# A change to a kernel

A Trainium2 kernel in raw Bass. Each change is traced through the code before it is run; then its result is given, and at the end why.

## The inputs

From the reference program:

~~~python
kernel_name = 'mk_macaron_d1_jaxref_r8_5af665'
~~~

The reference program's inputs, by name, type and shape:

~~~text
L0_attn_x: float32 [4, 512, 128]
L0_attn_Wq: float32 [128, 128]
L0_attn_bq: float32 [128]
L0_attn_Wk: float32 [128, 128]
L0_attn_bk: float32 [128]
L0_attn_Wv: float32 [128, 128]
L0_attn_bv: float32 [128]
L0_attn_Wp: float32 [128, 128]
L0_attn_bp: float32 [128]
L0_attn_Wo: float32 [128, 128]
L0_attn_bo: float32 [128]
L0_attn_u: float32 [1, 16, 1, 8]
L0_attn_v: float32 [1, 16, 1, 8]
L0_ffn_ln1_g: float32 [128]
L0_ffn_ln1_b: float32 [128]
L0_ffn_w1: float32 [512, 128]
L0_ffn_b1: float32 [512]
L0_ffn_ln2_g: float32 [512]
L0_ffn_ln2_b: float32 [512]
L0_ffn_w2: float32 [128, 512]
L0_ffn_b2: float32 [128]
~~~

## The kernel

This version passes the check below. Parts that the changes do not touch are left out, as marked.

~~~python
from contextlib import ExitStack
import numpy as np
import concourse.bass as bass
from concourse import mybir
F32 = mybir.dt.float32
F16 = mybir.dt.float16
U32 = mybir.dt.uint32
ALU = mybir.AluOpType
ACT = mybir.ActivationFunctionType
AX = mybir.AxisListType
B, S, D = 4, 512, 128
H, HP = 16, 8
HID = 512
NT = B * S // 128
HC = HID // 128
NI = 8
NQ = S // 4 // NI
NG = S // NI
KB = S // 32
EPS = 1e-5
SCALE = float(HP) ** -0.5
NP = NQ // 2
ZW = 2 * S - NI
ZB0 = S - NI + 2
STEPS = (27, 22)
TURN_STEPS = ({1: 1, 4: 2, 8: 3}, {0: 1, 3: 2, 6: 3})
XHAT1_STEPS = {12: 0, 16: 1, 19: 2, 22: 3}
TURN1_STEPS = {14: 0, 18: 1, 20: 2, 23: 3}
QK_STEPS = {17: 0, 20: 1, 22: 2, 24: 3}
QK_BANKS = ((0, 1), (0, 1), (4, 5), (0, 1))
VW = S + S // NI
LOADS_FIRST = 6
LOADS = 16
def macaron_kernel(nc, ins, out):
    x_d, w12_d, vectors_d, rows_d, wqkv_d, wo_d, wp_emb_d, ident_d = ins
    qs_dram = nc.dram_tensor("qs_scratch", (D, 2, 3, B * S), F16, kind="Internal").ap()
    qc_dram = nc.dram_tensor("qc_scratch", (D, 4, B * S), F16, kind="Internal").ap()
    kc_dram = nc.dram_tensor("kc_scratch", (D, 4, B, S), F16, kind="Internal").ap()
    z_dram = nc.dram_tensor("z_scratch", (D, 2, 3, 2 * S), F16, kind="Internal").ap()
    at_dram = nc.dram_tensor("attn_scratch", (H, HP, 16, 128), F32, kind="Internal").ap()
    with ExitStack() as ctx:
        def sb(name, shape, dt=F32):
            return ctx.enter_context(nc.sbuf_tensor(name, shape, dt))
        def sem(name):
            return ctx.enter_context(nc.semaphore(name))
        x = sb("x", [128, NT, D])
        xT = sb("xT", [128, B * S])
        xh = sb("xh", [128, 4, D])
        ident = sb("ident", [128, 128])
        ones = sb("ones", [128, 128])
        w1T = sb("w1T", [128, HID], F16)
        w2c = sb("w2c", [128, HC, D + 1])
        mean16 = sb("mean16", [128, 1], F16)
        half_const = sb("half_const", [128, D])
        rows = sb("rows", [128, 3, D])
        wo_sb = sb("wo_sb", [128, D])
        vectors = sb("vectors", [128, 19])
        cols = sb("cols", [128, 32])
        minus_half = sb("minus_half", [128, 8])
        stat = sb("stat", [128, 4, 6])
        mv = sb("mv", [128, NT, 2])
        rs = sb("rs", [128, NT])
        gmean = sb("gmean", [128, NT])
# ... lines 64 to 73 left out
        v_rep = sb("v_rep", [128, B * KB, D])
        v_diag = sb("v_diag", [128, 2, B * KB, 4, HP])
        sqsum = sb("sqsum", [128, 512])
        o_sb = sb("o_sb", [128, 2, 128])
        pairs = [ctx.enter_context(nc.psum_tensor(f"pair{i}", [128, 2, 512], F32)) for i in range(4)]
        ps = [pairs[i // 2][:, i % 2, :] for i in range(8)]
        pTf = pT[:, :, :, :].rearrange("p a q s -> p (a q s)")
        wq_sb, wk_sb, wv_sb, wp_sb = (pTf[:, 128 * n:128 * n + 128] for n in range(4))
# ... lines 82 to 86 left out
        half = pTf[:, 4096:8192].bitcast(F16).rearrange("p (a n) -> p a n", a=4)
        uh, ul, kh, kl = (half[:, n, :] for n in range(4))
        vl = pTf[:, 8192:8192 + B * VW // 2].bitcast(F16).rearrange("p (b n) -> p b n", b=B)
        vh = pTf[:, 14336:14336 + B * VW // 2].bitcast(F16).rearrange("p (b n) -> p b n", b=B)
        k_full = pTf[:, 9344:9344 + S]
        zs = pTf[:, 10240:12288].bitcast(F16).rearrange("p (a n) -> p a n", a=4)
        v_sb = pTf[:, 12288:14336].rearrange("p (t n) -> p t n", t=NT)
        w1_sb = pTf[:, 14336:14848].rearrange("p (c n) -> p c n", c=HC)
        w2_sb = pTf[:, 14848:15360]
        tern = pTf[:, 15360:16384].rearrange("p (a n) -> p a n", a=2)
        tmp_t = pTf[:, 4096:5120].rearrange("p (a n) -> p a n", a=2)
        vrf = v_rep[:, :, :].rearrange("p a n -> p (a n)")
        xT_high, xT_low = (vrf[:, n:n + 1024].bitcast(F16) for n in (0, 1024))
# ... lines 100 to 102 left out
        attnT = xT[:, :]
        rec = pTf[:, 2048:2304]
        rec_tokens = pTf[:, 2560:3584].rearrange("p (a n) -> p a n", a=2)
        recx = pTf[:, 4096:6144].rearrange("p (q h e) -> p q h e", q=NQ, h=H)
        g1c, lb1c, bqc, uc, vc, bkc, bpc = (vectors[:, n:n + 1] for n in range(7))
        g2c, lb2c, b1c = (vectors[:, n:n + HC] for n in (7, 11, 15))
        b2_row, bo_row, bv_row = (rows[:, n, :] for n in range(3))
        quc, qvc = cols[:, 0:1], cols[:, 1:2]
        wsum, wclip, wscale, wstep = (cols[:, n:n + 2] for n in (2, 4, 6, 8))
        half_step = cols[:, 10:11]
        gelu_b1 = cols[:, 12:12 + HC]
        pivot_sum = cols[:, 16:17]
        minus_pivot = cols[:, 17:18]
        x_in = [sem(f"x_in{b}") for b in range(B)]
        w_in = sem("w_in")
        vectors_in = sem("vectors_in")
        rows_in = sem("rows_in")
# ... lines 120 to 122 left out
        wo_in = sem("wo_in")
# ... lines 124 to 146 left out
        ff = [{n: sem(f"{n}{f}") for n in ("hid", "gelu", "squared", "sq_summed", "sq_split", "sq_mean",
                                          "gmean", "gmean_sq", "gvar", "gvar_eps", "grstd", "ffn",
                                          "x_const", "x_new")}
              for f in range(2)]
# ... lines 151 to 156 left out
        v_mm = sem("v_mm")
        q_high = sem("q_high")
        q_split = sem("q_split")
        v_extended = sem("v_extended")
        k_high = sem("k_high")
        k_split = sem("k_split")
        k_split_last = sem("k_split_last")
        v_ready = sem("v_ready")
        v_rep_in = sem("v_rep_in")
        z_out = sem("z_out")
        u_out = [sem(f"u_out{b}") for b in range(B)]
        k_out = sem("k_out")
        q_out = sem("q_out")
        staged = [sem("staged_even"), sem("staged_odd")]
        staged_first = sem("staged_first")
        v_diag_ready = sem("v_diag_ready")
        v_diag_zero = sem("v_diag_zero")
# ... lines 174 to 188 left out
        x_bo = sem("x_bo")
        x_attn = sem("x_attn")
        out_done = sem("out_done")
        def x_made(eng, f, t):
            if f == 0:
                eng.wait_ge(x_in[t // 4], 16)
            elif f == 1:
                eng.wait_ge(ff[0]["x_new"], t + 1)
            else:
                eng.wait_ge(x_attn, t // 4 + 1)
        block = ctx.enter_context(nc.Block())
        def sums(m):
            g, c = divmod(m, HC)
            return (HC - 1) * g + max(c, 1)
        def moments(g):
            return pairs[1 + g % 2]
        def out_tile(t):
            return moments(t // 4)[:, t % 4 // 2, t % 2 * (D + 1):(t % 2 + 1) * (D + 1)]
        def score_pair(n):
            return pairs[(0, 1, 3)[n % 3]]
        def slot_before(h, n):
            return h * NP + (n - 2) if n >= 3 else h * NP + ((6, 7, 5)[n] + 1 - NP)
        SQ0 = 2 * (D + 1) + 2
        def ln_bank(f, g):
            return 6 + g % 2
        def by_row(n, dst, src):
            if n == 0:
                return (dst.rearrange("p (j i g) -> p j i g", j=4, i=NI),
                        src.rearrange("p (j g i) -> p j i g", j=4, i=NI))
            return dst.rearrange("p (i g) -> p i g", i=NI), src.rearrange("p (g i) -> p i g", i=NI)
        def stage_content(eng, h, par, b, done):
            c_rows = qc_dram.rearrange("(h p) t n -> h (p t) n", p=HP)[h]
            dst = stage_c[32 * b:32 * b + 32, par, :].rearrange("r (j b m) -> r j b m", j=4, b=B)[:, :, b]
            src = c_rows[:, b * S:(b + 1) * S].rearrange("r (j m) -> r j m", j=4)
            eng.dma_start(dst, src).then_inc(done, 16)
        def stage_keys(eng, h, par, done):
            k_rows = kc_dram.rearrange("(h p) t b n -> h b (p t) n", p=HP)[h]
            eng.dma_start(stage_k[:, par, :], k_rows).then_inc(done, 16)
        def stage_queries(eng, h, par, done, rows_i=range(NI)):
            q_rows = qs_dram.rearrange("(h p) t k n -> h (p t) k n", p=HP)[h]
            for ii in rows_i:
                i = NI - 1 - ii
                src = q_rows.rearrange("r k (b m) -> r (k b) m", b=B)[:, :, i * NG:(i + 1) * NG]
                dst = stage_q[16 * ii:16 * ii + 16, par, :, :].rearrange(
                    "r k (b m) -> r (k b) m", b=B)[:, :, i * NG:(i + 1) * NG]
                eng.dma_start(dst, src).then_inc(done, 16)
        def rep_ap(view, dims):
            return bass.AP(view.tensor, view.offset, [list(view.ap[0])] + [list(d) for d in dims])
        @block.sync
        def _(sp):
# ... lines 239 to 247 left out
            def stage_pos(h, par):
                z_rows = z_dram.rearrange("(h p) t k n -> h (p t) k n", p=HP)[h]
                for kind, lo, hi in ((0, 0, ZW), (1, 0, S), (2, ZB0, ZW)):
                    zr = z_rows[:, kind, :]
                    src = bass.AP(zr.tensor, zr.offset + lo, [[1, NI]] + [list(zr.ap[0])] + [[1, hi - lo]])
                    sp.dma_start(stage_z[:, par, kind, lo:hi], src).then_inc(staged[par], 16)
# ... lines 254 to 256 left out
            for b in range(B):
                c = slice(b * S, (b + 1) * S)
                sp.wait_ge(q_split, 2 * b + 1)
                sp.dma_start(qs_dram[:, :, 1, c], rep_ap(vh[:, b, :], [(0, 2), (1, S)])).then_inc(q_out, 16)
                sp.wait_ge(v_extended, 2 * b + 2)
                sp.dma_start(qs_dram[:, :, 0, c], rep_ap(vl[:, b, :], [(NG, 2), (1, S)])).then_inc(q_out, 16)
                sp.dma_start(qs_dram[:, :, 2, c], rep_ap(vh[:, b, NG:], [(0, 2), (1, S)])).then_inc(q_out, 16)
                sp.wait_ge(q_split, 2 * b + 2)
                for t, src in ((0, uh), (2, ul)):
                    sp.dma_start(qc_dram[:, t:t + 2, c], rep_ap(src[:, c], [(0, 2), (1, S)]))\
                        .then_inc(u_out[b], 16)
                if b < B - 1:
                    sp.wait_ge(k_split, b + 1)
                else:
                    sp.wait_ge(k_split_last, 1)
                for t in (0, 2):
                    sp.dma_start(kc_dram[:, t:t + 2, b, :], rep_ap(kh[:, c], [(B * S, 2), (1, S)]))\
                        .then_inc(k_out, 16)
            sp.wait_ge(q_out, 16 * 3 * B)
            sp.wait_ge(stage_zero, 8)
            stage_queries(sp, 0, 0, staged[0], range(NI - 2))
            sp.wait_ge(k_out, 32 * B)
            stage_keys(sp, 0, 0, staged[0])
            sp.wait_ge(ff[0]["x_new"], NT)
            sp.wait_ge(v_ready, B)
            vr = v_rep[:, :, :].rearrange("p (t k) n -> p t k n", k=4)
            for quad in range(4):
                for kq in range(4):
                    sp.dma_start(vr[32 * quad:32 * quad + 32, :, kq, :],
                                 v_sb[32 * kq:32 * kq + 32, :, :]).then_inc(v_rep_in, 16)
            for b in range(B):
                sp.wait_ge(u_out[b], 32)
                stage_content(sp, 1, 1, b, staged[1])
            stage_keys(sp, 1, 1, staged[1])
            stage_queries(sp, 1, 1, staged[1])
            def stage(h, par):
                stage_pos(h, par)
                for b in range(B):
                    stage_content(sp, h, par, b, staged[par])
                stage_keys(sp, h, par, staged[par])
                stage_queries(sp, h, par, staged[par])
            sp.wait_ge(scores_ready, NP)
            stage(2, 0)
            def send_o(h, par):
                sp.wait_ge(o_ready, h + 1)
                sp.dma_start(at_dram[h].rearrange("p j n -> j p n"),
                             o_sb[:, par, :]).then_inc(o_out[par], 16)
# ... lines 304 to 311 left out
            def read_o(h):
                sp.dma_start(attnT[HP * h:HP * h + HP, :], at_dram[h]).then_inc(attn_in, 16)
# ... lines 314 to 329 left out
        def _(pool):
# ... lines 331 to 340 left out
            def ln_rstd(f, g, groups=1):
                s = ln[f]
                tiles = slice(4 * g, 4 * (g + groups))
                var, r = mv[:, tiles, 1], rs[:, tiles]
                pool.wait_ge(s["mean"], tiles.stop)
                m, a = (1.0, EPS) if f == 1 else (1 + EPS, EPS * EPS)
                nc.gpsimd.tensor_scalar(r, var, m, a, ALU.mult, ALU.add).then_inc(s["rstd0_"], groups)
                pool.wait_ge(s["rstd0_"], g + groups)
                nc.gpsimd.tensor_tensor(r, r, minus_half[:, 0:4 * groups], ALU.pow).then_inc(s["rstd"], groups)
            def ln_low(f, g):
                s = ln[f]
                c = slice(g * 512, (g + 1) * 512)
                pool.wait_ge(s["xT"], 2 * g + 2)
                nc.gpsimd.tensor_tensor(xT_low[:, c], xT[:, c], xT_high[:, c], ALU.subtract)\
                    .then_inc(s["xT_low"], 1)
            def ffn(f):
                s = ff[f]
                for n in range(STEPS[f]):
                    if n in TURN_STEPS[f] and (f == 0 or n):
                        ln_low(2 * f, TURN_STEPS[f][n])
                    if n in (1, 3) and f == 0:
                        ln_rstd(2 * f, (1, 3).index(n) + 2)
                    g = (n - 2) // 4
                    if n % 4 == 2 and g < B:
                        pool.wait_ge(ln[2 * f]["xhat"], 4 * g + 4)
                        if n == 2 and f == 0:
                            pool.wait_ge(const_ready, 1)
                        part = x[:, 4 * g:4 * g + 4, :]
                        nc.gpsimd.tensor_tensor(part, part, rep_ap(half_const[:, :], [(0, 4), (1, D)]), ALU.add)\
                            .then_inc(s["x_const"], 1)
                    g = (n - 8) // 4
                    if n % 4 == 0 and 0 <= g < B:
                        r, v = grs[:, 4 * g:4 * g + 4], gvar[:, 4 * g:4 * g + 4]
                        pool.wait_ge(s["gvar"], g + 1)
                        nc.gpsimd.tensor_scalar(r, v, 0.0, EPS, ALU.max, ALU.add).then_inc(s["gvar_eps"], 1)
                        pool.wait_ge(s["gvar_eps"], g + 1)
                        nc.gpsimd.tensor_tensor(r, r, minus_half[:, 0:4], ALU.pow).then_inc(s["grstd"], 1)
                    if f == 1:
                        continue
                    if n % 4 == 1 and 0 <= (n - 9) // 4 < B:
                        ln_rstd(1, (n - 9) // 4)
                    if n - 1 in QK_STEPS:
                        b = QK_STEPS[n - 1]
                        pool.wait_ge(q_split, 2 * b + 1)
                        nc.gpsimd.tensor_copy(vl[:, b, S:VW], vl[:, b, 1:NG + 1]).then_inc(v_extended, 1)
                        nc.gpsimd.tensor_copy(vh[:, b, S:VW], vh[:, b, 1:NG + 1]).then_inc(v_extended, 1)
                        if b < B - 1:
                            c = slice(b * S, (b + 1) * S)
                            pool.wait_ge(k_high, 2 * b + 2)
                            nc.gpsimd.tensor_tensor(kl[:, c], k_full, kh[:, c], ALU.subtract).then_inc(k_split, 1)
                    if n in (22, 24, 26):
                        b = (22, 24, 26).index(n)
                        pool.wait_ge(u_out[b], 32)
                        stage_content(pool, 0, 0, b, staged_first)
            ln_rstd(0, 0)
            ln_low(0, 0)
            ln_rstd(0, 1)
            ffn(0)
            pool.wait_ge(q_out, 16 * 3 * B)
            pool.wait_ge(stage_zero, 8)
            stage_queries(pool, 0, 0, staged_first, range(NI - 2, NI))
            pool.wait_ge(u_out[B - 1], 32)
            stage_content(pool, 0, 0, B - 1, staged_first)
            def spread_v(h, par):
                for quad in range(4):
                    q = slice(32 * quad, 32 * quad + 32)
                    pool.wait_ge(v_diag_ready, h * 4 + quad)
                    nc.gpsimd.tensor_copy(v_diag[q, par, :, quad, :],
                                          v_rep[q, :, bass.ds(h * HP, HP)]).then_inc(v_diag_ready, 1)
            nc.gpsimd.memset(v_diag[:, 1, :, :, :], 0.0).then_inc(v_diag_zero, 1)
            pool.wait_ge(v_diag_zero, 2)
            pool.wait_ge(v_rep_in, 16 * 16)
            spread_v(1, 1)
            pool.wait_ge(v_diag_ready, 8)
            for g in range(B):
                part = x[:, 4 * g:4 * g + 4, :]
                nc.gpsimd.tensor_tensor(part, part, rep_ap(bo_row, [(0, 4), (1, D)]), ALU.add)\
                    .then_inc(x_bo, 1)
            pool.wait_ge(x_bo, B)
            with pool.Fori(0, (H - 2) // 2) as it:
                for k in range(2):
                    pool.wait_ge(av_ready, it * 2 + (k + 1))
                    spread_v(it * 2 + (2 + k), k)
            pool.wait_ge(v_diag_ready, 4 * H)
            for b in (1, 3):
                c = slice(b * S, (b + 1) * S)
                pool.wait_ge(attn_in, 16 * H)
                pool.wait_ge(rec_out, 4 * (b // 2 + 1))
                nc.gpsimd.tensor_tensor(attnT[:, c], attnT[:, c], rec_tokens[:, b // 2, :], ALU.mult)\
                    .then_inc(attn_scaled_odd, 1)
# ... lines 431 to 437 left out
        @block.scalar
        def _(act):
            act.dma_start(pTf[:, 14336:15360], w12_d).then_inc(w_in, 16)
            act.dma_start(ident[:, :], ident_d).then_inc(ident_in, 16)
            act.dma_start(vectors[:, :], vectors_d).then_inc(vectors_in, 16)
            act.dma_start(rows[:, :, :].rearrange("p a n -> p (a n)"),
                          bass.AP(rows_d.tensor, rows_d.offset, [[0, 128], [1, 3 * D]])).then_inc(rows_in, 16)
            def ln_evac(f, g):
                s = ln[f]
                act.wait_ge(s["turned"], 4 * g + 4)
                c = slice(g * 512, (g + 1) * 512)
                src = ps[ln_bank(f, g)]
                if f == 1:
                    nc.scalar.activation(xT[:, c], src, ACT.Copy).then_inc(s["xT"], 1)
                else:
                    nc.scalar.activation(xT_high[:, c], src, ACT.Identity, scale=g1c, bias=lb1c)\
                        .then_inc(s["xT"], 1)
                    nc.scalar.activation(xT[:, c], src, ACT.Identity, scale=g1c, bias=lb1c)\
                        .then_inc(s["xT"], 1)
            def q_high_halves(b):
                if b == 0:
                    act.wait_ge(bias_cols_ready, 2)
                act.wait_ge(q_mm, b + 1)
                for n, (hi, bias) in enumerate(((vh[:, b, 0:S], qvc), (uh[:, b * S:(b + 1) * S], quc))):
                    dst, src = by_row(1 - n, hi, ps[QK_BANKS[b][0]])
                    nc.scalar.activation(dst, src, ACT.Identity, bias=bias).then_inc(q_high, 1)
            def k_high_half(b):
                act.wait_ge(k_mm, b + 1)
                nc.scalar.activation(kh[:, b * S:(b + 1) * S], ps[QK_BANKS[b][1]], ACT.Identity, bias=bkc).then_inc(k_high, 1)
                if b < B - 1:
                    if b:
                        act.wait_ge(k_split, b)
                    nc.scalar.activation(k_full, ps[QK_BANKS[b][1]], ACT.Identity, bias=bkc).then_inc(k_high, 1)
            def ffn(f):
                s = ff[f]
                for n in range(STEPS[f]):
                    g, c = divmod(n, HC)
                    if n < NT:
                        act.wait_ge(s["hid"], n + 1)
                        if g >= 2:
                            act.wait_ge(s["ffn"], 4 * (g - 1))
                        nc.scalar.activation(ge[:, n % 8, :], ps[n % 2], ACT.Gelu, scale=wstep[:, 0:1],
                                             bias=b1c[:, c:c + 1]).then_inc(s["gelu"], 1)
                    if n in TURN_STEPS[f]:
                        ln_evac(2 * f, TURN_STEPS[f][n])
                    m = n - 1
                    if 0 <= m < NT:
                        act.wait_ge(s["gelu"], m + 1)
                        if m == 0 and f == 0:
                            act.wait_ge(pivot_ready, 1)
                        if m >= 3:
                            act.wait_ge(s["sq_summed"], sums(m - 3))
                        nc.scalar.activation(sq[:, m % 3, :], ge[:, m % 8, :], ACT.Square,
                                             bias=minus_pivot).then_inc(s["squared"], 1)
                    if f == 1:
                        continue
                    if n == 5:
                        act.wait_ge(pos_mm, 1)
                        nc.scalar.activation(pf, ps[5], ACT.Identity, bias=bpc).then_inc(pos_f, 1)
                    if n in TURN1_STEPS:
                        ln_evac(1, TURN1_STEPS[n])
                    if n - 1 in QK_STEPS:
                        q_high_halves(QK_STEPS[n - 1])
                        k_high_half(QK_STEPS[n - 1])
            act.wait_ge(vectors_in, 16)
            nc.scalar.activation(gelu_b1, b1c, ACT.Gelu).then_inc(gelu_b1_ready, 1)
            ln_evac(0, 0)
            act.wait_ge(tern_turned, 1)
            nc.scalar.activation(w1T[:, :], ps[0], ACT.Copy).then_inc(w1_ready, 1)
            ffn(0)
            def exp_tile(h, q):
                if q % 2 == 0:
                    act.wait_ge(max_ready, h * NP + (q // 2 + 1))
                    if not (isinstance(h, int) and h * NQ + q < 6):
                        act.wait_ge(pT_ready, slot_before(h, q // 2))
                nc.scalar.activation(probs[:, q % 6, :], score_pair(q // 2)[:, q % 2, :], ACT.Exp,
                                     bias=negmax[:, q % 8:q % 8 + 1],
                                     accum_out=rowsum[:, bass.ds(h * NQ + q, 1)]).then_inc(probs_ready, 1)
            def take_o(h, par, pair):
                act.wait_ge(av_ready, h + 1)
                if not (isinstance(h, int) and h < 2):
                    act.wait_ge(o_out[par], pair * 16)
                nc.scalar.activation(o_sb[:, par, :], ps[4 + par][:, 0:128], ACT.Copy).then_inc(o_ready, 1)
            for h in range(2):
                for q in range(NQ):
                    exp_tile(h, q)
                    if h == 0 and 7 <= q < 11:
                        quad = q - 7
                        rows32 = slice(32 * quad, 32 * quad + 32)
                        act.wait_ge(v_diag_zero, 2)
                        act.wait_ge(v_rep_in, 16 * 16)
                        nc.scalar.activation(v_diag[rows32, 0, :, quad, :], v_rep[rows32, :, 0:HP],
                                             ACT.Copy).then_inc(v_diag_ready, 1)
            for h in range(2, 4):
                for q in range(NQ):
                    exp_tile(h, q)
                    if q == 3:
                        take_o(h - 2, h % 2, 0)
            with act.Fori(0, (H - 4) // 2) as it:
# ... lines 537 to 544 left out
            for b in (1, 3):
                for n in range(4):
                    act.wait_ge(rec_turned, n + 1)
                    nc.scalar.activation(
                        rec_tokens[:, b // 2, :].rearrange("p (j q i) -> p q j i", j=4, q=NQ)[:, 4 * n:4 * n + 4],
# ... lines 550 to 554 left out
        def _(dve):
            steps = [0]
            def chain(ins):
                ins.then_inc(dve_step, 1)
                steps[0] += 1
                dve.wait_ge(dve_step, steps[0])
            def ln_stats(f, g):
                s = ln[f]
                for t in range(4 * g, 4 * g + 4):
                    x_made(dve, f, t)
                    if t == 4 * g and (g or f):
                        dve.wait_ge(ln[f if g else f - 1]["mean"], 4 * g if g else NT)
                    nc.vector.bn_stats(stat[:, t % 4, :], x[:, t, :]).then_inc(s["stat"], 1)
                for t in range(4 * g, 4 * g + 4):
                    dve.wait_ge(s["stat"], t + 1)
                    nc.vector.bn_aggr(mv[:, t, :], stat[:, t % 4, :]).then_inc(s["mean"], 1)
            def ln_xhat(f, t):
                s = ln[f]
                dve.wait_ge(s["rstd"], t // 4 + 1)
                if t >= 4:
                    dve.wait_ge(s["turned"], t - 3)
                nc.vector.tensor_scalar(xh[:, t % 4, :], x[:, t, :], mv[:, t, 0:1], rs[:, t:t + 1],
                                        ALU.subtract, ALU.mult).then_inc(s["xhat"], 1)
            def ln_xhats(f, g):
                for t in range(4 * g, 4 * g + 4):
                    ln_xhat(f, t)
            def ternary(n, w):
                sc = wscale[:, n:n + 1]
                nc.vector.tensor_scalar(tmp_t[:, 0, :], w, sc, 0.5, ALU.mult, ALU.is_gt)
                chain(nc.vector.tensor_scalar(tmp_t[:, 1, :], w, sc, -0.5, ALU.mult, ALU.is_lt))
                nc.vector.tensor_tensor(tern[:, n, :], tmp_t[:, 0, :], tmp_t[:, 1, :], ALU.subtract)\
                    .then_inc(tern_ready, 1)
                dve.wait_ge(tern_ready, n + 1)
# ... lines 588 to 617 left out
            def centre_w2():
                dve.wait_ge(w2g_ready, 1)
                dve.wait_ge(w2_summed, 1)
                nc.vector.scalar_tensor_tensor(w2c[:, :, 0:D], rep_ap(ps[4][:, 0:D], [(0, HC), (1, D)]),
                                               -1.0 / HID, w2g, ALU.mult, ALU.add).then_inc(w2_ready, 1)
                dve.wait_ge(rows_in, 16)
                dve.wait_ge(const_summed, 1)
                nc.vector.scalar_tensor_tensor(half_const[:, :], b2_row, 0.5, ps[2][:, 0:D],
                                               ALU.mult, ALU.add).then_inc(const_ready, 1)
            def split_positions():
                dve.wait_ge(pos_f, 1)
                dve.wait_ge(zs_zero, 1)
                chain(nc.vector.tensor_copy(zs[:, 0, 0:S], pf))
                nc.vector.tensor_copy(zs[:, 2, S + 1:2 * S], zs[:, 0, 0:S - 1]).then_inc(pos_split, 1)
                chain(nc.vector.tensor_tensor(zs[:, 1, 0:S], pf, zs[:, 0, 0:S], ALU.subtract))
                nc.vector.tensor_copy(zs[:, 3, S + 1:2 * S], zs[:, 1, 0:S - 1]).then_inc(pos_split, 1)
            def query_biases():
                for dst, src in ((quc, uc), (qvc, vc)):
                    chain(nc.vector.tensor_tensor(dst, bqc, src, ALU.add))
                    nc.vector.tensor_scalar(dst, dst, SCALE, None, ALU.mult).then_inc(bias_cols_ready, 1)
                dve.wait_ge(qkv_weights_in, 16)
                nc.vector.tensor_scalar(wq_s, wq_sb, SCALE, None, ALU.mult).then_inc(wq_scaled, 1)
            def add_attention(b):
                dve.wait_ge(wo_mm, b + 1)
                dve.wait_ge(x_bo, B)
                nc.vector.tensor_tensor(x[:, 4 * b:4 * b + 4, :], x[:, 4 * b:4 * b + 4, :],
                                        ps[4 + b % 2].rearrange("p (t n) -> p t n", t=4), ALU.add)\
                    .then_inc(x_attn, 1)
            def ffn(f):
                s = ff[f]
                for n in range(STEPS[f]):
# ... lines 649 to 680 left out
                    if n % 4 == 1 and 0 <= g < B:
                        dve.wait_ge(s["grstd"], g + 1)
                        dve.wait_ge(s["x_const"], g + 1)
                        for t in range(4 * g, 4 * g + 4):
                            nc.vector.scalar_tensor_tensor(x[:, t, :], out_tile(t)[:, 0:D], grs[:, t:t + 1],
                                                           x[:, t, :], ALU.mult, ALU.add).then_inc(s["x_new"], 1)
                    if f == 1:
                        continue
# ... lines 689 to 698 left out
                    if n in XHAT1_STEPS:
                        ln_xhats(1, XHAT1_STEPS[n])
                    if n - 1 in QK_STEPS:
                        q_low_halves(QK_STEPS[n - 1])
                        if QK_STEPS[n - 1] == B - 1:
                            k_low_half(B - 1)
                    if n - 2 in QK_STEPS:
                        v_bias(QK_STEPS[n - 2])
            def q_low_halves(b):
                c = slice(b * S, (b + 1) * S)
                dve.wait_ge(q_high, 2 * b + 2)
                for n, (hi, lo, bias) in enumerate(((vh[:, b, 0:S], vl[:, b, 0:S], qvc), (uh[:, c], ul[:, c], quc))):
                    dst, src = by_row(1 - n, lo, ps[QK_BANKS[b][0]])
                    high = by_row(1 - n, hi, ps[QK_BANKS[b][0]])[0]
                    for j in range(4 if n else 1):
                        part = (slice(None), j) if n else (slice(None),)
                        ins = nc.vector.scalar_tensor_tensor(dst[part], src[part], bias, high[part],
                                                             ALU.add, ALU.subtract)
                    ins.then_inc(q_split, 1)
            def k_low_half(b):
                c = slice(b * S, (b + 1) * S)
                dve.wait_ge(k_high, 2 * b + 1)
                nc.vector.scalar_tensor_tensor(kl[:, c], ps[QK_BANKS[b][1]], bkc, kh[:, c], ALU.add, ALU.subtract)\
                    .then_inc(k_split_last, 1)
            def v_bias(b):
                dve.wait_ge(v_mm, b + 1)
                nc.vector.tensor_tensor(v_sb[:, 4 * b:4 * b + 4, :], ps[2].rearrange("p (t n) -> p t n", t=4),
                                        rep_ap(bv_row, [(0, 4), (1, D)]), ALU.add).then_inc(v_ready, 1)
            centre_w2()
            ffn(0)
            for b in range(B):
                dve.wait_ge(u_out[b], 32)
            dve.wait_ge(k_out, 32 * B)
            dve.wait_ge(q_out, 16 * 3 * B)
            def row_max(h, n):
                dve.wait_ge(scores_ready, h * NP + (n + 1))
                nc.vector.tensor_reduce(negmax[:, 2 * n % 8:2 * n % 8 + 2], score_pair(n)[:, :, :], AX.X,
                                        ALU.max, negate=True).then_inc(max_ready, 1)
            def turn(h, par, n):
                dve.wait_ge(probs_ready, h * NQ + (2 * n + 2))
                if n == 0 and isinstance(h, int) and h == 1:
                    dve.wait_ge(v_rep_in, 16 * 16)
                if n == 0 and not (isinstance(h, int) and h < 2):
                    dve.wait_ge(av_ready, h - 1)
                nc.vector.transpose(pT[:, par, 2 * n:2 * n + 2, :].rearrange("p a s -> p (a s)"),
                                    probs[:, 2 * n % 6:2 * n % 6 + 2, :].rearrange("p a s -> p (a s)"))\
                    .then_inc(pT_ready, 1)
            def head(h, par, first=False):
                for n in range(NP):
                    row_max(h, n)
                    if n >= 1:
                        turn(h, par, n - 1)
                    elif not first:
                        turn(h - 1, 1 - par, NP - 1)
# ... lines 753 to 769 left out
            def scale_attention(b):
                for n in range(4):
                    dve.wait_ge(rec_turned, n + 1)
                    r = ps[n].rearrange("p (q j b i) -> p b q j i", q=4, j=4, b=B)[:, b]
                    a = av[:, b, 4 * n:4 * n + 4]
                    ins = nc.vector.tensor_tensor(a, a, r, ALU.mult)
                ins.then_inc(attn_scaled, 1)
# ... lines 777 to 787 left out
        def _(pe):
# ... lines 789 to 792 left out
            def turn_weights(n, bank):
                pe.wait_ge(tern_ready, n + 1)
                for c in range(HC):
                    ins = nc.tensor.transpose(bank[:, c * 128:(c + 1) * 128],
                                              tern[:, n, c * 128:(c + 1) * 128], ident[:, :])
                ins.then_inc(tern_turned, 1)
            def ln_turn(f, t):
                s = ln[f]
                g = t // 4
                pe.wait_ge(s["xhat"], t + 1)
                if g >= 2:
                    pe.wait_ge(s["xT"], (g - 1) * (1 if f == 1 else 2))
                elif f == 1:
                    pe.wait_ge(ln[0]["xT"], 2 * B)
                nc.tensor.transpose(ps[ln_bank(f, g)][:, (t % 4) * 128:(t % 4 + 1) * 128], xh[:, t % 4, :],
                                    ident[:, :]).then_inc(s["turned"], 1)
            def mean_squares(s, g):
                pe.wait_ge(s["sq_split"], 2 * g + 2)
                for t in range(4):
                    k = slice(t * 128, (t + 1) * 128)
                    o = moments(g)[:, 0, SQ0 + t:SQ0 + t + 1]
                    mm(o, sq_high[:, k], mean16[:, :], start=True, stop=False)
                    ins = mm(o, sq_low[:, k], mean16[:, :], start=False, stop=True)
                ins.then_inc(s["sq_mean"], 1)
            def ffn(f):
                s = ff[f]
                for n in range(STEPS[f]):
# ... lines 820 to 859 left out
                    if n == 3:
                        pe.wait_ge(pos_weights_in, 16)
                        pe.wait_ge(pivot_ready, 1)
                        mm(ps[5], wp_sb, embT, start=True, stop=True).then_inc(pos_mm, 1)
                    if n == 2:
                        for bank, src, ready, done in ((4, w2g, w2g_ready, w2_summed),
                                                       (2, w2b, w2b_ready, const_summed)):
                            pe.wait_ge(ready, 1)
                            for c in range(HC):
                                ins = mm(ps[bank][:, 0:D], ones[:, :], src[:, c, :], start=(c == 0),
                                         stop=(c == HC - 1))
                            ins.then_inc(done, 1)
                    if n in TURN1_STEPS:
                        for t in range(4):
                            ln_turn(1, 4 * TURN1_STEPS[n] + t)
                    if n in QK_STEPS:
                        q_product(QK_STEPS[n])
                        k_product(QK_STEPS[n])
                    if n - 1 in QK_STEPS:
                        v_product(QK_STEPS[n - 1])
            def q_product(b):
                pe.wait_ge(ln[1]["xT"], b + 1)
                if b == 0:
                    pe.wait_ge(wq_scaled, 1)
                    pe.wait_ge(qkv_weights_in, 16)
                    pe.wait_ge(ff[0]["gelu"], NT)
                elif b == 2:
                    pe.wait_ge(ff[0]["x_new"], NT)
                else:
                    pe.wait_ge(q_split, 2 * ((b + 1) // 2))
                mm(ps[QK_BANKS[b][0]], wq_s, xT[:, b * S:(b + 1) * S], start=True, stop=True).then_inc(q_mm, 1)
            def k_product(b):
                if b % 2:
                    pe.wait_ge(k_split, (b + 1) // 2)
                mm(ps[QK_BANKS[b][1]], wk_sb, xT[:, b * S:(b + 1) * S], start=True, stop=True).then_inc(k_mm, 1)
            def v_product(b):
                if b:
                    pe.wait_ge(v_ready, b)
                else:
                    pe.wait_ge(ff[0]["x_new"], 3 * 4)
                for t in range(4):
                    c = slice(b * S + t * 128, b * S + (t + 1) * 128)
                    ins = mm(ps[2][:, t * 128:(t + 1) * 128], xT[:, c], wv_sb, start=True, stop=True)
                ins.then_inc(v_mm, 1)
            pe.wait_ge(ident_in, 16)
            for t in range(4):
                ln_turn(0, t)
            turn_weights(0, ps[0])
            pe.wait_ge(gelu_b1_ready, 1)
            mm(ps[5][:, 0:HC], ones[:, :], gelu_b1, start=True, stop=True).then_inc(pivot_summed, 1)
            pe.wait_ge(w1_ready, 1)
            ffn(0)
            pe.wait_ge(v_ready, B)
            def scores(h, par, q):
                if not (isinstance(h, int) and h * NQ + q < 6):
                    pe.wait_ge(probs_ready, slot_before(h, q // 2) * 2 + (q % 2 - 1))
                bank = score_pair(q // 2)[:, q % 2, :]
                def rows(a, j):
                    return a.rearrange("k (b g) -> k b g", g=NG)[:, :, j * NQ + q]
                all_rows = stage_c[:, par, :].rearrange("k (m g) -> k m g", g=NQ)[:, :, q]
                for j in range(4):
                    mm(bank[32 * j:32 * j + 32, :], all_rows[:, 32 * j:32 * j + 32], stage_k[:, par, :],
                       start=True, stop=False, skip_group_check=True)
                for j in range(4):
                    a0 = 128 * j + NI * q
                    o = bank[32 * j:32 * j + 32, :]
                    m0 = S - NI - a0
                    mm(o, rows(stage_q[:, par, 0, :], j), stage_z[:, par, 0, m0:m0 + S], start=False,
                       stop=False, skip_group_check=True)
                for j in range(4):
                    a0 = 128 * j + NI * q
                    n = a0 + NI
                    m0 = S - NI - a0
                    mm(bank[32 * j:32 * j + 32, 0:n], rows(stage_q[:, par, 1, :], j),
                       stage_z[:, par, 1, m0:m0 + n], start=False, stop=False, skip_group_check=True)
                for j in range(4):
                    a0 = 128 * j + NI * q
                    m0 = S - NI - a0
                    ins = mm(bank[32 * j:32 * j + 32, a0 + 2:S], rows(stage_q[:, par, 2, :], j),
                             stage_z[:, par, 2, m0 + a0 + 2:m0 + S], start=False, stop=True,
                             skip_group_check=True)
                if q % 2:
                    ins.then_inc(scores_ready, 1)
# ... lines 943 to 955 left out
            LAG = 6
            def head(h, par, staged_count, first=False):
                pe.wait_ge(staged[par], staged_count)
                for q in range(NQ):
                    scores(h, par, q)
                    if not first and q >= LAG:
                        values(h - 1, 1 - par, q - LAG)
                if not first:
                    for kb in range(NQ - LAG, KB):
                        values(h - 1, 1 - par, kb)
# ... lines 966 to 985 left out
            for b in range(B):
# ... lines 987 to 989 left out
                for t in range(4):
                    ins = mm(ps[4 + b % 2][:, t * 128:(t + 1) * 128],
                             attnT[:, b * S + t * 128:b * S + (t + 1) * 128], wo_sb[:, :],
                             start=True, stop=True)
                ins.then_inc(wo_mm, 1)
                if b == 2:
                    for t in range(4):
# ... lines 997 to 1000 left out
def kernel(**inputs):
# ... lines 1002 to 1006 left out
    ang = pos[:, None] * inv_freq[None, :]
    emb = np.concatenate([np.sin(ang), np.cos(ang)], axis=-1).astype(np.float32)
    nc = bacc.Bacc("TRN2", target_bir_lowering=False, num_devices=1)
    a = {n: np.asarray(v) for n, v in inputs.items()}
    at = {n[3:]: v for n, v in a.items()}
    vectors = [at[n].reshape(-1) for n in ("ffn_ln1_g", "ffn_ln1_b", "attn_bq", "attn_u", "attn_v", "attn_bk",
                                           "attn_bp", "ffn_ln2_g", "ffn_ln2_b", "ffn_b1")]
    laid_out = [
        ("x", at["attn_x"]),
        ("w12", np.concatenate([at["ffn_w1"].reshape(HC, 128, D).transpose(1, 0, 2).reshape(128, HID),
                                at["ffn_w2"]], axis=1)),
        ("vectors", np.concatenate(vectors).reshape(-1, 128).T),
        ("rows", np.concatenate([at["ffn_b2"], at["attn_bo"], at["attn_bv"]])),
        ("wqkv", np.concatenate([at["attn_Wq"], at["attn_Wk"], at["attn_Wv"]], axis=1)),
        ("wo", at["attn_Wo"]),
        ("wp_emb", np.concatenate([at["attn_Wp"], emb.T], axis=1)),
        ("ident", np.eye(128, dtype=np.float32)),
    ]
    arrays, args = {}, []
    for name, value in laid_out:
        value = np.ascontiguousarray(value)
        arrays[f"in_{name}"] = value
        args.append(nc.dram_tensor(f"in_{name}", value.shape, mybir.dt.from_np(value.dtype),
                                   kind="ExternalInput").ap())
    out = nc.dram_tensor("out_0", (B, S, D), F32, kind="ExternalOutput").ap()
# ... lines 1032 to 1035 left out
~~~

## The check

Each version is built for the chip and then run in the instruction-level simulator with its race detector on. The run must end, and the outputs must be finite and agree with the reference within bounds. A version can fail by a data race, a semaphore race, a deadlock, NaN or inf, wrong values, a read of memory that it has not written, or a refusal by the build. The simulator fills memory that was never written with NaN and refuses most reads of bytes that still belong to an earlier tile.

## Change 1, to the kernel above

~~~diff
--- before.py
+++ after.py
@@ -29,6 +29,8 @@
 QK_STEPS = {17: 0, 20: 1, 22: 2, 24: 3}
 QK_BANKS = ((0, 1), (0, 1), (4, 5), (0, 1))
 VW = S + S // NI
+V_GROUPS = 4 * B
+V_EARLY = 6
 LOADS_FIRST = 6
 LOADS = 16
 def macaron_kernel(nc, ins, out):
@@ -52,9 +54,9 @@
         w2c = sb("w2c", [128, HC, D + 1])
         mean16 = sb("mean16", [128, 1], F16)
         half_const = sb("half_const", [128, D])
-        rows = sb("rows", [128, 3, D])
+        rows = sb("rows", [128, 2, D])
         wo_sb = sb("wo_sb", [128, D])
-        vectors = sb("vectors", [128, 19])
+        vectors = sb("vectors", [128, 20])
         cols = sb("cols", [128, 32])
         minus_half = sb("minus_half", [128, 8])
         stat = sb("stat", [128, 4, 6])
@@ -90,7 +92,6 @@
         vh = pTf[:, 14336:14336 + B * VW // 2].bitcast(F16).rearrange("p (b n) -> p b n", b=B)
         k_full = pTf[:, 9344:9344 + S]
         zs = pTf[:, 10240:12288].bitcast(F16).rearrange("p (a n) -> p a n", a=4)
-        v_sb = pTf[:, 12288:14336].rearrange("p (t n) -> p t n", t=NT)
         w1_sb = pTf[:, 14336:14848].rearrange("p (c n) -> p c n", c=HC)
         w2_sb = pTf[:, 14848:15360]
         tern = pTf[:, 15360:16384].rearrange("p (a n) -> p a n", a=2)
@@ -106,7 +107,8 @@
         recx = pTf[:, 4096:6144].rearrange("p (q h e) -> p q h e", q=NQ, h=H)
         g1c, lb1c, bqc, uc, vc, bkc, bpc = (vectors[:, n:n + 1] for n in range(7))
         g2c, lb2c, b1c = (vectors[:, n:n + HC] for n in (7, 11, 15))
-        b2_row, bo_row, bv_row = (rows[:, n, :] for n in range(3))
+        bvc = vectors[:, 19:20]
+        b2_row, bo_row = (rows[:, n, :] for n in range(2))
         quc, qvc = cols[:, 0:1], cols[:, 1:2]
         wsum, wclip, wscale, wstep = (cols[:, n:n + 2] for n in (2, 4, 6, 8))
         half_step = cols[:, 10:11]
@@ -161,8 +163,9 @@
         k_high = sem("k_high")
         k_split = sem("k_split")
         k_split_last = sem("k_split_last")
-        v_ready = sem("v_ready")
-        v_rep_in = sem("v_rep_in")
+        v_copied = [sem("v_copied_even"), sem("v_copied_odd")]
+        bv_mm = sem("bv_mm")
+        bo_ready = sem("bo_ready")
         z_out = sem("z_out")
         u_out = [sem(f"u_out{b}") for b in range(B)]
         k_out = sem("k_out")
@@ -204,10 +207,19 @@
             return pairs[1 + g % 2]
         def out_tile(t):
             return moments(t // 4)[:, t % 4 // 2, t % 2 * (D + 1):(t % 2 + 1) * (D + 1)]
+        def v_bank(n):
+            return 2 + n % 2 if n < V_EARLY else 2 + (n - V_EARLY) % 4
+        def v_groups(step):
+            early = [k + 1 for k in QK_STEPS if QK_STEPS[k] < B - 1]
+            if step in early:
+                return range(2 * early.index(step), 2 * early.index(step) + 2)
+            return range(V_EARLY, V_GROUPS) if step - 1 in QK_STEPS else ()
         def score_pair(n):
             return pairs[(0, 1, 3)[n % 3]]
         def slot_before(h, n):
             return h * NP + (n - 2) if n >= 3 else h * NP + ((6, 7, 5)[n] + 1 - NP)
+        def v_tiles(n):
+            return v_rep[:, 4 * n:4 * n + 4, :].rearrange("p a n -> p (a n)")
         SQ0 = 2 * (D + 1) + 2
         def ln_bank(f, g):
             return 6 + g % 2
@@ -277,13 +289,6 @@
             stage_queries(sp, 0, 0, staged[0], range(NI - 2))
             sp.wait_ge(k_out, 32 * B)
             stage_keys(sp, 0, 0, staged[0])
-            sp.wait_ge(ff[0]["x_new"], NT)
-            sp.wait_ge(v_ready, B)
-            vr = v_rep[:, :, :].rearrange("p (t k) n -> p t k n", k=4)
-            for quad in range(4):
-                for kq in range(4):
-                    sp.dma_start(vr[32 * quad:32 * quad + 32, :, kq, :],
-                                 v_sb[32 * kq:32 * kq + 32, :, :]).then_inc(v_rep_in, 16)
             for b in range(B):
                 sp.wait_ge(u_out[b], 32)
                 stage_content(sp, 1, 1, b, staged[1])
@@ -409,9 +414,12 @@
                                           v_rep[q, :, bass.ds(h * HP, HP)]).then_inc(v_diag_ready, 1)
             nc.gpsimd.memset(v_diag[:, 1, :, :, :], 0.0).then_inc(v_diag_zero, 1)
             pool.wait_ge(v_diag_zero, 2)
-            pool.wait_ge(v_rep_in, 16 * 16)
+            for par in range(2):
+                pool.wait_ge(v_copied[par], V_GROUPS // 2)
+            spread_v(0, 0)
             spread_v(1, 1)
             pool.wait_ge(v_diag_ready, 8)
+            pool.wait_ge(bo_ready, 1)
             for g in range(B):
                 part = x[:, 4 * g:4 * g + 4, :]
                 nc.gpsimd.tensor_tensor(part, part, rep_ap(bo_row, [(0, 4), (1, D)]), ALU.add)\
@@ -441,7 +449,7 @@
             act.dma_start(ident[:, :], ident_d).then_inc(ident_in, 16)
             act.dma_start(vectors[:, :], vectors_d).then_inc(vectors_in, 16)
             act.dma_start(rows[:, :, :].rearrange("p a n -> p (a n)"),
-                          bass.AP(rows_d.tensor, rows_d.offset, [[0, 128], [1, 3 * D]])).then_inc(rows_in, 16)
+                          bass.AP(rows_d.tensor, rows_d.offset, [[0, 128], [1, 2 * D]])).then_inc(rows_in, 16)
             def ln_evac(f, g):
                 s = ln[f]
                 act.wait_ge(s["turned"], 4 * g + 4)
@@ -499,6 +507,10 @@
                     if n - 1 in QK_STEPS:
                         q_high_halves(QK_STEPS[n - 1])
                         k_high_half(QK_STEPS[n - 1])
+                    for m in v_groups(n - 1):
+                        if m % 2 == 0:
+                            act.wait_ge(v_mm, m + 1)
+                            nc.scalar.activation(v_tiles(m), ps[v_bank(m)], ACT.Copy).then_inc(v_copied[0], 1)
             act.wait_ge(vectors_in, 16)
             nc.scalar.activation(gelu_b1, b1c, ACT.Gelu).then_inc(gelu_b1_ready, 1)
             ln_evac(0, 0)
@@ -521,13 +533,6 @@
             for h in range(2):
                 for q in range(NQ):
                     exp_tile(h, q)
-                    if h == 0 and 7 <= q < 11:
-                        quad = q - 7
-                        rows32 = slice(32 * quad, 32 * quad + 32)
-                        act.wait_ge(v_diag_zero, 2)
-                        act.wait_ge(v_rep_in, 16 * 16)
-                        nc.scalar.activation(v_diag[rows32, 0, :, quad, :], v_rep[rows32, :, 0:HP],
-                                             ACT.Copy).then_inc(v_diag_ready, 1)
             for h in range(2, 4):
                 for q in range(NQ):
                     exp_tile(h, q)
@@ -702,8 +707,10 @@
                         q_low_halves(QK_STEPS[n - 1])
                         if QK_STEPS[n - 1] == B - 1:
                             k_low_half(B - 1)
-                    if n - 2 in QK_STEPS:
-                        v_bias(QK_STEPS[n - 2])
+                    for m in v_groups(n - 1):
+                        if m % 2:
+                            dve.wait_ge(v_mm, m + 1)
+                            nc.vector.tensor_copy(v_tiles(m), ps[v_bank(m)]).then_inc(v_copied[1], 1)
             def q_low_halves(b):
                 c = slice(b * S, (b + 1) * S)
                 dve.wait_ge(q_high, 2 * b + 2)
@@ -720,12 +727,11 @@
                 dve.wait_ge(k_high, 2 * b + 1)
                 nc.vector.scalar_tensor_tensor(kl[:, c], ps[QK_BANKS[b][1]], bkc, kh[:, c], ALU.add, ALU.subtract)\
                     .then_inc(k_split_last, 1)
-            def v_bias(b):
-                dve.wait_ge(v_mm, b + 1)
-                nc.vector.tensor_tensor(v_sb[:, 4 * b:4 * b + 4, :], ps[2].rearrange("p (t n) -> p t n", t=4),
-                                        rep_ap(bv_row, [(0, 4), (1, D)]), ALU.add).then_inc(v_ready, 1)
             centre_w2()
             ffn(0)
+            dve.wait_ge(bv_mm, 1)
+            dve.wait_ge(rows_in, 16)
+            nc.vector.tensor_tensor(bo_row, bo_row, ps[6][:, 0:D], ALU.add).then_inc(bo_ready, 1)
             for b in range(B):
                 dve.wait_ge(u_out[b], 32)
             dve.wait_ge(k_out, 32 * B)
@@ -736,8 +742,6 @@
                                         ALU.max, negate=True).then_inc(max_ready, 1)
             def turn(h, par, n):
                 dve.wait_ge(probs_ready, h * NQ + (2 * n + 2))
-                if n == 0 and isinstance(h, int) and h == 1:
-                    dve.wait_ge(v_rep_in, 16 * 16)
                 if n == 0 and not (isinstance(h, int) and h < 2):
                     dve.wait_ge(av_ready, h - 1)
                 nc.vector.transpose(pT[:, par, 2 * n:2 * n + 2, :].rearrange("p a s -> p (a s)"),
@@ -875,8 +879,8 @@
                     if n in QK_STEPS:
                         q_product(QK_STEPS[n])
                         k_product(QK_STEPS[n])
-                    if n - 1 in QK_STEPS:
-                        v_product(QK_STEPS[n - 1])
+                    for m in v_groups(n):
+                        v_product(m)
             def q_product(b):
                 pe.wait_ge(ln[1]["xT"], b + 1)
                 if b == 0:
@@ -892,14 +896,24 @@
                 if b % 2:
                     pe.wait_ge(k_split, (b + 1) // 2)
                 mm(ps[QK_BANKS[b][1]], wk_sb, xT[:, b * S:(b + 1) * S], start=True, stop=True).then_inc(k_mm, 1)
-            def v_product(b):
-                if b:
-                    pe.wait_ge(v_ready, b)
-                else:
+            def v_product(m):
+                b, t = divmod(m, 4)
+                if m == 0:
                     pe.wait_ge(ff[0]["x_new"], 3 * 4)
-                for t in range(4):
-                    c = slice(b * S + t * 128, b * S + (t + 1) * 128)
-                    ins = mm(ps[2][:, t * 128:(t + 1) * 128], xT[:, c], wv_sb, start=True, stop=True)
+                elif m == V_EARLY:
+                    pe.wait_ge(ff[0]["x_new"], NT)
+                if m in (V_EARLY + 2, V_EARLY + 3):
+                    pe.wait_ge(q_split, 2 * 3)
+                    pe.wait_ge(k_split, 3)
+                elif m >= V_EARLY + 4:
+                    pe.wait_ge(v_copied[m % 2], m // 2 - 1)
+                elif m >= 2:
+                    pe.wait_ge(v_copied[m % 2], m // 2)
+                for kq in range(4):
+                    tokens = xT[:, b * S + 128 * t + 32 * kq:b * S + 128 * t + 32 * kq + 32]
+                    for j in range(4):
+                        ins = mm(ps[v_bank(m)][32 * j:32 * j + 32, kq * D:(kq + 1) * D], tokens, wv_sb,
+                                 start=True, stop=True, skip_group_check=True)
                 ins.then_inc(v_mm, 1)
             pe.wait_ge(ident_in, 16)
             for t in range(4):
@@ -909,7 +923,12 @@
             mm(ps[5][:, 0:HC], ones[:, :], gelu_b1, start=True, stop=True).then_inc(pivot_summed, 1)
             pe.wait_ge(w1_ready, 1)
             ffn(0)
-            pe.wait_ge(v_ready, B)
+            pe.wait_ge(wo_in, 16)
+            pe.wait_ge(vectors_in, 16)
+            mm(ps[6][:, 0:D], rep_ap(bvc, [(0, D)]), wo_sb[:, :], start=True, stop=True).then_inc(bv_mm, 1)
+            for par in range(2):
+                pe.wait_ge(v_copied[par], V_GROUPS // 2)
+            pe.wait_ge(bo_ready, 1)
             def scores(h, par, q):
                 if not (isinstance(h, int) and h * NQ + q < 6):
                     pe.wait_ge(probs_ready, slot_before(h, q // 2) * 2 + (q % 2 - 1))
@@ -1010,13 +1029,13 @@
     a = {n: np.asarray(v) for n, v in inputs.items()}
     at = {n[3:]: v for n, v in a.items()}
     vectors = [at[n].reshape(-1) for n in ("ffn_ln1_g", "ffn_ln1_b", "attn_bq", "attn_u", "attn_v", "attn_bk",
-                                           "attn_bp", "ffn_ln2_g", "ffn_ln2_b", "ffn_b1")]
+                                           "attn_bp", "ffn_ln2_g", "ffn_ln2_b", "ffn_b1", "attn_bv")]
     laid_out = [
         ("x", at["attn_x"]),
         ("w12", np.concatenate([at["ffn_w1"].reshape(HC, 128, D).transpose(1, 0, 2).reshape(128, HID),
                                 at["ffn_w2"]], axis=1)),
         ("vectors", np.concatenate(vectors).reshape(-1, 128).T),
-        ("rows", np.concatenate([at["ffn_b2"], at["attn_bo"], at["attn_bv"]])),
+        ("rows", np.concatenate([at["ffn_b2"], at["attn_bo"]])),
         ("wqkv", np.concatenate([at["attn_Wq"], at["attn_Wk"], at["attn_Wv"]], axis=1)),
         ("wo", at["attn_Wo"]),
         ("wp_emb", np.concatenate([at["attn_Wp"], emb.T], axis=1)),
~~~

### Trace

1. The hunks in order:
   - Constants `V_GROUPS = 16` and `V_EARLY = 6`.
   - `rows` shrinks to [128,2,128] and `vectors` grows to 20 columns.
   - `v_sb` (pTf 12288:14336) disappears; `bvc` is column 19.
   - Semaphores `v_ready` and `v_rep_in` go; `v_copied` (two), `bv_mm` and `bo_ready` come.
   - Helpers `v_bank`, `v_groups` and `v_tiles`.
   - SP loses the 16 replication DMAs and two waits.
   - Pool spreads head 0 itself and waits for `bo_ready`.
   - ACT loads 2*D of rows, copies even groups, and loses the head-0 spread.
   - DVE copies odd groups, adds into `bo_row`, and loses `v_bias` and a wait in `turn`.
   - PE: new `v_product`, a bias matmul into bank 6, and new waits before scores.
   - Host: bv moves from rows to vectors.

2. Host layout. Seven 128-vectors, then 4+4+4 columns, make 19, so `attn_bv` is column 19, matching `bvc`. The rows are b2 and bo, 256 values, matching `[1, 2 * D]`. SBUF shrinks. Two semaphores are added net.

3. Which steps issue groups? `early` is [18, 21, 23] from QK steps 17, 20, 22. Step 18 gives 0,1; step 21 gives 2,3; step 23 gives 4,5; step 25 gives 6..15. ACT and DVE use `v_groups(n - 1)`, so n = 19, 22, 24, 26, and `STEPS[0]` = 27 reaches 26. All 16 groups are produced and copied, 8 on each engine, matching `V_GROUPS // 2`.

4. Does the direct product give the old layout? Group m = 4b+t. For kq, `tokens` is 32 columns of xT from b*512+128t+32kq, and its product goes to partitions 32j..32j+31, columns kq*128.., for j = 0..3. `v_tiles(m)` is v_rep[:, 4m:4m+4], so v_rep[32j+r, 4m+kq] holds token 128m+32kq+r. The removed DMA put v_sb[32kq+r, t] at vr[32quad+r, t, kq]: the same. Each output is 32 partitions by 128 fp32 in one bank, and 4*128 = 512 fill it. Every matmul has `start=True`, so nothing accumulates, and a bit clear in the zero region loses nothing. The Trainium skill puts the column tile at the output's start partition 0/32/64/96 and lets different column tiles write one bank.

5. Bank reuse. Groups 0..5 alternate banks 2,3; from 6 on the banks run 2,3,4,5,2,3,4,5,2,3.
   - m=0 waits x_new 12. Banks 2,3 are `moments` for g = 0 and 2, whose outputs were read by x_new 1..12; g=3 sits in banks 4,5.
   - m=2 waits v_copied[0] >= 1, the copy of m=0 in bank 2. m=3 likewise with the odd count.
   - m=6 waits [0] >= 3, copies of 0,2,4; bank 2 last held 4. m=7 waits [1] >= 3: 1,3,5.
   - m=8 takes bank 4, last holding q of b=2; q_split 6 means both DVE halves finished, and those waited for q_high 6. m=9 takes bank 5; k_split 3 follows k_high 6, both ACT reads.
   - m=10 waits [0] >= 4, the fourth even copy being m=6 in bank 2. m=12 waits 5: m=8. m=14 waits 6: m=10. m=15 waits [1] >= 6: m=11 in bank 3.
   Each count names the last occupant. One engine alone increments each of these semaphores, so different increments cannot meet a wait.

6. Are early copies overwriting live data in v_rep? m=0..3 cover vrf 0:2048, exactly `xT_high` and `xT_low`. Their readers are Pool's `ln_low` and the hidden-layer matmuls. `q_product(0)` at PE step 17 waits `ff[0]["gelu"]` 16, which needs all hid, and the group-0 matmul follows it. m=4,5 cover 2048:3072 and come at step 23, after `q_product(2)` at step 22 waited x_new 16, so FFN 0's products are consumed. Lines 100 to 102 may put other views into vrf; they are left out, and whether one holds something needed by step 24 cannot be read.

7. Progress. PE 18 needs x_new 12, from DVE before its n=19 copy. PE 21 needs the copies at ACT and DVE n=19, which need only PE 18. PE 22 needs x_new 16, which DVE issues before its n=22 copy of m=3, whose source is PE 21. PE 25 needs q_split 6 (DVE 23), k_split 3 (Pool 23), and then copies at n=26. ACT and DVE reach n=26 through `q_high_halves(3)`, `q_low_halves(3)` and `k_low_half(3)` at n=25, fed by PE 24. PE 24 needs q_split 4 and k_split 2, both earlier. No cycle in the printed lines.

8. Bias folding. The value weights are divided by the row sum, so bv adds bv to every token's attention, and bv @ Wo to the output. `mm(ps[6][:, 0:D], rep_ap(bvc, [(0, D)]), wo_sb)` gives out[m,n] = sum_k bv[k]*wo[k,n] on every row. The partition dim keeps its own step; a free step of 0 only repeats. DVE adds it to `bo_row` with one PSUM input, legal. Pool reads after `bo_ready`. Values agree.

9. Is bank 6 free? Its last LN use is `ln_evac(1, 2)`; PE's `q_product(3)` waited ln[1] xT 4. `score_pair(2)` is banks 6,7, and PE waits `bo_ready` before any scores. Closed.

10. `wo_in` is now waited before the first scores. The load's issue lies in lines not printed. If it stood on SP behind `scores_ready`, this would hang; the printed SP parts show no such load, and `wo_sb` has its own buffer. This stays open, not shown.

11. Removed SP waits. `x_new` and `v_ready` also ordered later work.
   - Stage par 1 keys and queries still wait u_out for all b, each content write its own u_out[b]; all of them come after SP's wait for q_split 8, hence after `q_product(2)`.
   - `turn` for h=1 overwrites pT par 1 (8192..16383). v_sb no longer exists. vl and vh are covered by DVE's q_out waits. k_full's Pool reads are covered by k_split 3, seen by PE before scores.
   - zs is read by the z_out DMAs; head 0's scores need staged z, which comes from z_dram, though that wait is in omitted lines.
   - wv_sb at pTf 256:384 is overwritten by turn(0), which follows scores that PE issues after the last v product.

12. First scores write banks 0..3, 6, 7. Banks 0,1 were last read by DVE `q_low_halves(3)`/`k_low_half(3)` at n=25, before odd copy 8 and `bo_ready` on the same engine; ACT's `k_high_half(3)` preceded k_high, which DVE waited on. Banks 2,3 are closed by both v_copied waits of 8.

13. Pool. `spread_v(0, 0)` waits v_diag_ready 0..3, the first satisfied at once; `spread_v(1, 1)` continues at 4..7, total 8. Both run after v_diag_zero 2 and all copies. The x += bo write lost the x_new order through v_rep_in, but `bo_ready` follows DVE's last x_new and all ln-1 reads of x. `rows_in` is waited before the in-place add, and b2_row is another row.

14. No fault shows on the printed lines. The riskiest new access is the early copy into v_rep over xT_high and xT_low; it is closed by `pe.wait_ge(ff[0]["gelu"], NT)` in `q_product(0)` with x_new 12 behind it. Remaining doubt: the unseen place of the wo load and the unseen views of vrf. The forecast is a pass.

Verdict before the run: it passes the check (chance of passing: 79 in 100).

### Result

The version passed the check. It also gave the right result on a Trainium2 chip.

## Why change 1 passed

A near version failed with a data race:

~~~text
RaceCondition: Serialization hazard (Pool instruction with Q7 core 0 reading SBUF partitions 96-111 then Pool instruction with Q7 core 6 reading SBUF partitions 96-111): the earlier instruction is Pool instruction #72 and engine Pool is only synchronized with Pool instructions through #71 when the current instruction issues; two Q7 cores both reading, or both writing, the same 16 SBUF partitions at the same time can corrupt data and hang the Pool engine (seen on trn2 hardware). Make the Pool engine wait for the earlier instruction's completion before it issues the current one.
Earlier instruction:
[cut]
~~~

From that version to this one:

~~~diff
--- before.py
+++ after.py
@@ -419,4 +419,5 @@
             spread_v(0, 0)
             spread_v(1, 1)
+            pool.wait_ge(v_diag_ready, 8)
             pool.wait_ge(bo_ready, 1)
             for g in range(B):
@@ -928,4 +929,5 @@
             for par in range(2):
                 pe.wait_ge(v_copied[par], V_GROUPS // 2)
+            pe.wait_ge(bo_ready, 1)
             def scores(h, par, q):
                 if not (isinstance(h, int) and h * NQ + q < 6):
~~~

The place most easily broken is on Pool, between the last copy of `spread_v(1, 1)` and the first `x_bo` add. In `spread_v` each copy waits for `h * 4 + quad`, so the quad-3 copy of head 1 waits for 7 and nothing inside the function waits for its own increment to 8. That copy starts at partition 96, so core 0 reads 96-111; the add starts at 0, so core 6 reads them.

`pool.wait_ge(v_diag_ready, 8)` keeps them apart. `pool.wait_ge(bo_ready, 1)` waits on DVE and says nothing about Pool's own copy. The message of the near version, which lacks the wait for 8, fits: #72 is likely that quad-3 copy, with Pool synchronised through #71, and the later instruction likely the first add.

The rule, two Q7 cores both reading, or both writing, the same 16 partitions need a completion wait, comes from the message. The Trainium skill's GPSIMD page supports its base: consecutive Pool instructions are no barrier between cores. The kernel before the change has the same wait.

The other differing line, `pe.wait_ge(bo_ready, 1)`, orders DVE's read of `ps[6]` before scores reach that bank. The message does not concern it; leaving out that line alone is not run.

The trace in hindsight. The forecast was right. Step 13 came nearest: it counted v_diag_ready to "total 8" and took the order of the x adds from `bo_ready`, but never asked whether quad 3's copy and the first add could meet on partitions 96-111, so the wait for 8 went uncredited. Step 9 did close bank 6 with `bo_ready`. Step 14 put the greatest risk in v_rep, not there.

Steps 6, 7, 8, 10 and 11 rest partly on left-out lines: other views of vrf, the loop positions of x_new, the division by the row sum, the wo load and the z staging wait. The pass shows that the wo load arrives and that no unseen view or missing z wait broke this run.

To carry over. When Pool work on a 32-partition slice is followed by Pool work on all 128 partitions, check for a wait on the last slice's own completion count or an explicit drain; a wait on the semaphore of another engine that has not waited for that slice's completion, directly or through other engines, or the slice's wait for its predecessor, does not cover it.
